# A change to a kernel

A Trainium2 kernel in Tile. Each change is traced through the code before it is run; then its result is given, and at the end why.

## The inputs

From the reference program:

~~~python
kernel_name = 'mk_xattn_seq_d2_seqx_r4_306c3e'
~~~

The reference program's inputs, by name, type and shape:

~~~text
x: float32 [128, 128, 256]
ctx_1024: float32 [128, 128, 256]
L0_xattn_ln1_g: float32 [256]
L0_xattn_ln1_b: float32 [256]
L0_xattn_sa_wq: float32 [256, 256]
L0_xattn_sa_bq: float32 [256]
L0_xattn_sa_wk: float32 [256, 256]
L0_xattn_sa_bk: float32 [256]
L0_xattn_sa_wv: float32 [256, 256]
L0_xattn_sa_bv: float32 [256]
L0_xattn_sa_wo: float32 [256, 256]
L0_xattn_sa_bo: float32 [256]
L0_xattn_ln2_g: float32 [256]
L0_xattn_ln2_b: float32 [256]
L0_xattn_ca_wq: float32 [256, 256]
L0_xattn_ca_bq: float32 [256]
L0_xattn_ca_wk: float32 [256, 256]
L0_xattn_ca_bk: float32 [256]
L0_xattn_ca_wv: float32 [256, 256]
L0_xattn_ca_bv: float32 [256]
L0_xattn_ca_wo: float32 [256, 256]
L0_xattn_ca_bo: float32 [256]
L0_xattn_ln3_g: float32 [256]
L0_xattn_ln3_b: float32 [256]
L0_xattn_fc1_w: float32 [256, 1024]
L0_xattn_fc1_b: float32 [1024]
L0_xattn_fc2_w: float32 [1024, 256]
L0_xattn_fc2_b: float32 [256]
L1_xattn_trans_W: float32 [512, 256]
L1_xattn_trans_b: float32 [256]
~~~

## The kernel

This version passes the check below. Lines that stand in the diff are not repeated here, as marked.

~~~python
from contextlib import ExitStack
import numpy as np
import concourse.bass as bass
import concourse.tile as tile
from concourse import mybir
from concourse._compat import with_exitstack
F32 = mybir.dt.float32
F32R = mybir.dt.float32r
BF16 = mybir.dt.bfloat16
F16 = mybir.dt.float16
AF = mybir.ActivationFunctionType
ALU = mybir.AluOpType
AX = mybir.AxisListType
P = 128
E = 256
H = 16
HD = 16
FF = 1024
EPS = 1e-5
G = 2
# ... lines 21 to 26 stand in the diff
    x_d, c_d = a["x"], a["ctx_1024"]
    NB = x_d.shape[0]
# ... lines 29 to 34 stand in the diff
    nc.sync.dma_start(ident, a["ident"])
    ident16 = cp.tile([P, P], BF16, name="ident16")
    nc.vector.tensor_copy(ident16, ident)
    ctab = cp.tile([P, P], F32, name="ctab")
    stab = cp.tile([P, P], F32, name="stab")
    ntab = cp.tile([P, P], F32, name="ntab")
    nc.sync.dma_start(ctab, a["rope_cos"])
    nc.sync.dma_start(stab, a["rope_sin"])
    nc.vector.tensor_scalar(ntab, stab, -1.0, None, ALU.mult)
    mhalf = cp.tile([P, G], F32, name="mhalf")
# ... lines 45 to 56 stand in the diff
        return t
# ... lines 58 to 185 stand in the diff
            nc.vector.bn_aggr(mv[:, b], st[:, b])
        nc.gpsimd.tensor_scalar(rs, mv[:, :, 1], EPS, None, ALU.add)
        nc.gpsimd.tensor_tensor(rs, rs, mhalf, ALU.pow)
        for b in range(G):
            nc.vector.tensor_scalar(xn[:, b], t[:, b], mv[:, b, 0:1], rs[:, b : b + 1], ALU.subtract, ALU.mult)
# ... lines 191 to 207 stand in the diff
            nc.vector.scalar_tensor_tensor(t1[:, m].rearrange("p (g t) -> p g t", g=G), src, bm, bc(ctab), ALU.add, ALU.mult)
            nc.vector.scalar_tensor_tensor(
# ... lines 210 to 309 stand in the diff
                [(aT[0][:, k, b * P : (b + 1) * P], aT[1][:, k, b * P : (b + 1) * P]) for k in range(2)],
# ... lines 311 to 348 stand in the diff
                    pf[:, m2, :],
# ... lines 350 to 395 stand in the diff
                po[:, b, :],
                [(x3T[0][:, k, bs], x3T[1][:, k, bs]) for k in range(2)] + [(tT[0][:, k, bs], tT[1][:, k, bs]) for k in range(2)],
# ... lines 398 to 409 stand in the diff
    "ln3_g", "ln3_b", "fc1_w", "fc1_b", "fc2_w", "fc2_b", "W", "b",
]
def _full(name):
    if name in ("x", "ctx_1024"):
        return name
    if name in ("W", "b"):
        return f"L1_xattn_trans_{name}"
    return f"L0_xattn_{name}"
def _constants():
    inv = (1.0 / 10000.0 ** (np.arange(0, HD, 2, dtype=np.float32) / np.float32(HD))).astype(np.float32)
    f = np.outer(np.arange(P, dtype=np.float32), inv).astype(np.float32)
    cos = np.repeat(np.cos(f).T.astype(np.float32), H, axis=0)
    sin = np.repeat(np.sin(f).T.astype(np.float32), H, axis=0)
    return {
        "ident": np.eye(P, dtype=np.float32),
        "rope_cos": np.ascontiguousarray(cos),
        "rope_sin": np.ascontiguousarray(sin),
    }
def kernel(**inputs):
    import concourse.bacc as _bacc
    from concourse.bass_utils import run_bass_kernel_spmd as _run
    nc = _bacc.Bacc("TRN2", target_bir_lowering=False, num_devices=1)
    arrays, args = {}, {}
    data = {n: np.ascontiguousarray(inputs[_full(n)]) for n in _INS}
    data.update(_constants())
    for name, arr in data.items():
        arrays[f"in_{name}_dram"] = arr
# ... lines 437 to 443 stand in the diff
~~~

## The check

Each version is built for the chip and then run in the instruction-level simulator with its race detector on. The run must end, and the outputs must be finite and agree with the reference within bounds. A version can fail by a data race, a semaphore race, a deadlock, NaN or inf, wrong values, a read of memory that it has not written, or a refusal by the build. The simulator fills memory that was never written with NaN and refuses most reads of bytes that still belong to an earlier tile. Tile gives a tile its slot at its first write; tiles of one tag take their slots in the order in which the code first writes them, while other ready work may be reordered; a deadlock over slots is found when the kernel is built.

## Change 1, to the kernel above

~~~diff
--- before.py
+++ after.py
@@ -21,6 +21,14 @@
 T = G * P
 NV = 49
 BIG = -1.0e30
+PB = {"s1": 1, "s2": 1, "av": 1, "pA": 1, "pC": 1, "pE": 2, "pF": 1}
+PTAG = {"A": "pA", "C": "pC", "E": "pE", "G": "pF", "F": "pF"}
+NBUF = {
+    "fA": 1, "fC": 2, "fE": 1, "fF": 2, "xnA": 1, "xnC": 1, "xnE": 1, "th": 1, "at0": 1, "at1": 1,
+    "t1A": 1, "t2A": 1, "t1C": 1, "t2C": 1, "partsA": 1, "partsC": 1,
+    "p": 3, "ph": 3, "pl": 3, "g": 2, "xt": 5, "ctC": 1, "ctF": 1, "st": 3, "v": 6,
+}
+SP = {"c": (0.0, 0.5), "f": (0.0, 0.5), "e": (0.5, 1.0), "a": (0.5, 1.0)}
 @with_exitstack
 def xattn_kernel(ctx: ExitStack, tc: tile.TileContext, a: dict, out: bass.AP):
     nc = tc.nc
@@ -29,6 +37,7 @@
     NG = NB // G
     cp = ctx.enter_context(tc.tile_pool(name="cp", bufs=1))
     wk = ctx.enter_context(tc.tile_pool(name="wk", bufs=2))
+    sp = ctx.enter_context(tc.tile_pool(name="sp", bufs=3))
     dr = ctx.enter_context(tc.tile_pool(name="dr", bufs=3, space=bass.MemoryType.DRAM))
     ps = ctx.enter_context(tc.tile_pool(name="ps", bufs=2, space=bass.MemoryType.PSUM))
     ident = cp.tile([P, P], F32, name="ident")
@@ -45,12 +54,14 @@
     nc.vector.memset(mhalf, -0.5)
     ones3 = cp.tile([3, P], BF16, name="ones3")
     nc.vector.memset(ones3, 1.0)
-    zero = cp.tile([P, 4, P], BF16, name="zero")
+    zero = wk.tile([P, P], BF16, name="zero", tag="ph", bufs=NBUF["ph"])
     nc.vector.memset(zero, 0.0)
-    mask_qk = cp.tile([P, 4, P], BF16, name="mask_qk")
-    mask_kq = cp.tile([P, 4, P], BF16, name="mask_kq")
-    nc.gpsimd.affine_select(mask_qk, zero, [[0, 4], [-1, P]], ALU.is_ge, BIG, base=0, channel_multiplier=1)
-    nc.gpsimd.affine_select(mask_kq, zero, [[0, 4], [1, P]], ALU.is_ge, BIG, base=0, channel_multiplier=-1)
+    mask_qk = cp.tile([P, P], BF16, name="mask_qk")
+    mask_kq = cp.tile([P, P], BF16, name="mask_kq")
+    nc.gpsimd.affine_select(mask_qk, zero, [[-1, P]], ALU.is_ge, BIG, base=0, channel_multiplier=1)
+    nc.gpsimd.affine_select(mask_kq, zero, [[1, P]], ALU.is_ge, BIG, base=0, channel_multiplier=-1)
+    mask_qk4 = mask_qk.rearrange("p (o t) -> p o t", o=1).broadcast_to((P, 4, P))
+    mask_kq4 = mask_kq.rearrange("p (o t) -> p o t", o=1).broadcast_to((P, 4, P))
     def col(name, src, n):
         t = cp.tile([P, n], F32, name=name)
         nc.sync.dma_start(t, src.rearrange("(k p) -> p k", p=P), allow_slow_non_contiguous=True)
@@ -58,128 +69,134 @@
     g1, b1 = col("g1", a["ln1_g"], 2), col("b1", a["ln1_b"], 2)
     g2, b2 = col("g2", a["ln2_g"], 2), col("b2", a["ln2_b"], 2)
     g3, b3 = col("g3", a["ln3_g"], 2), col("b3", a["ln3_b"], 2)
-    def load_w(src, k, n):
-        w = wk.tile([P, k, n], F32, name="wraw", tag="gh", bufs=1)
-        nc.sync.dma_start(w, src.rearrange("(k p) n -> p k n", p=P))
-        return w
-    def permuted(w):
-        wp = wk.tile([P, 2, E], F32, name="wp", tag="fl", bufs=3)
-        for k in range(2):
-            for m in range(2):
-                nc.vector.tensor_copy(
-                    wp[:, k, m * P : (m + 1) * P].rearrange("p (i h) -> p i h", i=8),
-                    w[:, k, :].rearrange("p (h m i) -> p m i h", h=H, m=2)[:, m],
-                )
-        return wp
-    def split_w(name, w, k, n, g=None, scale=None):
-        hi = cp.tile([P, k, n], F32R, name=f"{name}_h")
-        lo = cp.tile([P, k, n], F32R, name=f"{name}_l")
-        sc = w
-        if g is not None or scale is not None:
-            sc = wk.tile([P, k, n], F32, name="wsc", tag="gl", bufs=1)
-            for i in range(k):
-                nc.vector.tensor_scalar(
-                    sc[:, i], w[:, i], 1.0 if g is None else g[:, i : i + 1], scale or 1.0, ALU.mult, ALU.mult
-                )
-        nc.scalar.copy(hi, sc)
-        nc.vector.tensor_tensor(lo, sc, hi.bitcast(F32), ALU.subtract)
-        return hi, lo
-    def bias_cols(name, src_ap, w, n, lnb, scale, perm):
-        nt = n // P
-        bt = cp.tile([P, nt], F32, name=f"{name}_b")
-        if perm:
-            v = src_ap.rearrange("(h m i o) -> m i h o", h=H, m=2, o=1)
-            for m in range(2):
-                for i in range(8):
-                    nc.sync.dma_start(bt[i * 16 : (i + 1) * 16, m : m + 1], v[m, i], allow_slow_non_contiguous=True)
-        else:
-            nc.sync.dma_start(bt, src_ap.rearrange("(k p) -> p k", p=P), allow_slow_non_contiguous=True)
-        if lnb is not None:
-            acc = ps.tile([P, 512], F32, name="mm")
-            for m in range(nt):
-                for k in range(2):
-                    lhsT = w[:, k, m * P : (m + 1) * P]
-                    nc.tensor.matmul(acc[:, m : m + 1], lhsT, lnb[:, k : k + 1], start=(k == 0), stop=(k == 1))
-            nc.vector.tensor_tensor(bt, bt, acc[:, :nt], ALU.add)
-        if scale is not None:
-            nc.vector.tensor_scalar(bt, bt, scale, None, ALU.mult)
-        return bt
     def row_parts(name, src_row):
         n = src_row.shape[-1]
         parts = cp.tile([3, n], BF16, name=f"{name}_p")
         r = src_row
         for i in range(3):
-            p = wk.tile([1, n], BF16, name=f"{name}_p{i}", tag="ph")
+            p = wk.tile([1, n], BF16, name=f"{name}_p{i}", tag="ph", bufs=NBUF["ph"])
             nc.vector.tensor_copy(p, r)
             nc.sync.dma_start(parts[i : i + 1, :], p)
             if i < 2:
-                r2 = wk.tile([1, n], F32, name=f"{name}_r{i}", tag="tm", bufs=3)
+                r2 = wk.tile([1, n], F32, name=f"{name}_r{i}", tag="xnA", bufs=NBUF["xnA"])
                 nc.vector.tensor_tensor(r2, r, p, ALU.subtract)
                 r = r2
         return parts
     def row(name, src):
-        t = wk.tile([1, src.shape[0]], F32, name=name, tag="xt")
+        t = wk.tile([1, src.shape[0]], F32, name=name, tag="xt", bufs=NBUF["xt"])
         nc.sync.dma_start(t, src.rearrange("(o n) -> o n", o=1))
         return t
+    def sb(tag, shape, dtype, name):
+        return wk.tile(shape, dtype, name=name, tag=tag, bufs=NBUF[tag])
+    def pb(sg, shape, dtype=F32, name="mm"):
+        tag = PTAG.get(sg, sg)
+        return ps.tile(shape, dtype, name=name, tag=tag, bufs=PB[tag])
     W, B = {}, {}
-    for pre, g, b in (("sa", g1, b1), ("ca", g2, b2)):
-        for n in "qkv":
-            ln = pre == "sa" or n == "q"
-            w = load_w(a[f"{pre}_w{n}"], 2, E)
-            qk = n != "v"
-            scale = HD ** -0.5 if n == "q" else None
-            if qk:
-                w = permuted(w)
-            W[pre + n] = split_w(pre + n, w, 2, E, g if ln else None, scale)
-            B[pre + n] = bias_cols(pre + n, a[f"{pre}_b{n}"], w, E, b if ln else None, scale, qk)
-        w = load_w(a[f"{pre}_wo"], 2, E)
-        W[pre + "o"] = split_w(pre + "o", w, 2, E)
-        acc = ps.tile([P, 512], F32, name="mm")
-        for k in range(2):
-            nc.tensor.matmul(acc[:1, :E], B[pre + "v"][:, k : k + 1], w[:, k, :], start=(k == 0), stop=(k == 1))
-        bo = row(pre + "bo", a[f"{pre}_bo"])
-        nc.vector.tensor_tensor(bo, bo, acc[:1, :E], ALU.add)
-        B[pre + "o"] = row_parts(pre + "bo", bo)
-    w = load_w(a["fc1_w"], 2, FF)
-    W["f1"] = split_w("f1", w, 2, FF, g3)
-    B["f1"] = bias_cols("f1", a["fc1_b"], w, FF, b3, None, False)
-    w = load_w(a["fc2_w"], 8, E)
-    W["f2"] = split_w("f2", w, 8, E)
+    def prepare(name, src, kt, n, g=None, perm=False, scale=None, bias=None, lnb=None, row_bias=None):
+        hi = cp.tile([P, kt, n], F32R, name=f"{name}_h")
+        lo = cp.tile([P, kt, n], F32R, name=f"{name}_l")
+        nt = n // P
+        if bias is not None and row_bias is None:
+            bt = cp.tile([P, nt], F32, name=f"{name}_b")
+            if perm:
+                v = bias.rearrange("(h m i o) -> m i h o", h=H, m=2, o=1)
+                for m in range(2):
+                    for i in range(8):
+                        nc.sync.dma_start(bt[i * 16 : (i + 1) * 16, m : m + 1], v[m, i], allow_slow_non_contiguous=True)
+            else:
+                nc.sync.dma_start(bt, bias.rearrange("(k p) -> p k", p=P), allow_slow_non_contiguous=True)
+        acc = None
+        if lnb is not None or row_bias is not None:
+            acc = pb("E", [P, 512])
+        cw = min(n, 512)
+        for k in range(kt):
+            for c in range(0, n, cw):
+                raw = wk.tile([P, cw], F32, name="raw", tag="p", bufs=NBUF["p"])
+                nc.sync.dma_start(raw, src[k * P : (k + 1) * P, c : c + cw])
+                if perm:
+                    wp = wk.tile([P, cw], F32, name="wp", tag="t2C", bufs=NBUF["t2C"])
+                    for m in range(2):
+                        nc.vector.tensor_copy(
+                            wp[:, m * P : (m + 1) * P].rearrange("p (i h) -> p i h", i=8),
+                            raw.rearrange("p (h m i) -> p m i h", h=H, m=2)[:, m],
+                        )
+                    raw = wp
+                if lnb is not None:
+                    for m in range(cw // P):
+                        mc = k * nt + c // P + m
+                        nc.tensor.matmul(
+                            acc[:, mc : mc + 1], raw[:, m * P : (m + 1) * P], lnb[:, k : k + 1],
+                            start=True, stop=True,
+                        )
+                if row_bias is not None:
+                    nc.tensor.matmul(acc[:1, :n], row_bias[:, k : k + 1], raw, start=(k == 0), stop=(k == kt - 1))
+                sc = raw
+                if g is not None or scale is not None:
+                    sc = wk.tile([P, cw], F32, name="wsc", tag="gh", bufs=NBUF["g"])
+                    nc.vector.tensor_scalar(
+                        sc, raw, 1.0 if g is None else g[:, k : k + 1], scale or 1.0, ALU.mult, ALU.mult
+                    )
+                nc.scalar.copy(hi[:, k, c : c + cw], sc)
+                nc.vector.tensor_tensor(lo[:, k, c : c + cw], sc, hi[:, k, c : c + cw].bitcast(F32), ALU.subtract)
+        W[name] = (hi, lo)
+        if row_bias is not None:
+            r = row(name + "_r", bias)
+            nc.vector.tensor_tensor(r, r, acc[:1, :n], ALU.add)
+            B[name] = row_parts(name, r)
+        elif bias is not None:
+            if lnb is not None:
+                for k in range(kt):
+                    nc.vector.tensor_tensor(bt, bt, acc[:, k * nt : (k + 1) * nt], ALU.add)
+            if scale is not None:
+                nc.vector.tensor_scalar(bt, bt, scale, None, ALU.mult)
+            B[name] = bt
+    QS = HD ** -0.5
+    prepare("saq", a["sa_wq"], 2, E, g1, True, QS, a["sa_bq"], b1)
+    prepare("sak", a["sa_wk"], 2, E, g1, True, None, a["sa_bk"], b1)
+    prepare("sav", a["sa_wv"], 2, E, g1, False, None, a["sa_bv"], b1)
+    prepare("cak", a["ca_wk"], 2, E, None, True, None, a["ca_bk"])
+    prepare("cav", a["ca_wv"], 2, E, None, False, None, a["ca_bv"])
+    prepare("sao", a["sa_wo"], 2, E, bias=a["sa_bo"], row_bias=B["sav"])
+    prepare("caq", a["ca_wq"], 2, E, g2, True, QS, a["ca_bq"], b2)
+    prepare("cao", a["ca_wo"], 2, E, bias=a["ca_bo"], row_bias=B["cav"])
+    prepare("f1", a["fc1_w"], 2, FF, g3, False, None, a["fc1_b"], b3)
+    prepare("f2", a["fc2_w"], 8, E)
     B["f2"] = row_parts("f2b", row("f2r", a["fc2_b"]))
-    w = load_w(a["W"], 4, E)
-    W["t"] = split_w("t", w, 4, E)
+    prepare("t", a["W"], 4, E)
     B["t"] = row_parts("tb", row("tr", a["b"]))
-    NST = 2
-    qst = [cp.tile([98, H, T], BF16, name=f"qst{i}") for i in range(NST)]
-    kst = [cp.tile([98, H, T], BF16, name=f"kst{i}") for i in range(NST)]
-    vst = [cp.tile([P, G, H, NV], BF16, name=f"vst{i}") for i in range(NST)]
+    NST, NVT = NBUF["st"], NBUF["v"]
+    qst = [cp.tile([98, H, P], BF16, name=f"qst{i}") for i in range(NST)]
+    kst = [cp.tile([98, H, P], BF16, name=f"kst{i}") for i in range(NST)]
+    vst = [cp.tile([P, H, NV], BF16, name=f"vst{i}") for i in range(NVT)]
     for i in range(NST):
         nc.gpsimd.memset(kst[i][96:98], -1.0)
-        nc.gpsimd.memset(vst[i][:, :, :, 48:49], 1.0)
+    for i in range(NVT):
+        nc.gpsimd.memset(vst[i][:, :, 48:49], 1.0)
     def mm3(o, lh, rh, first=True, last=True):
         seq = []
         for (xh, xl), (yh, yl) in zip(lh, rh):
             seq += [(xh, yh), (xh, yl), (xl, yh)]
         for i, (x, y) in enumerate(seq):
-            nc.tensor.matmul(o, x, y, start=first and i == 0, stop=last and i == len(seq) - 1)
-    def split_T(name, psum, n):
-        tg, nb = ("c", 2) if name == "cT" else ("f", 3)
-        hi = wk.tile([P, 2, n], F32R, name=f"{name}h", tag=f"{tg}h", bufs=nb)
-        lo = wk.tile([P, 2, n], F32R, name=f"{name}l", tag=f"{tg}l", bufs=nb)
+            nc.tensor.matmul(
+                o, x, y, start=first and i == 0, stop=last and i == len(seq) - 1, skip_group_check=not first
+            )
+    def split_T(sg, name, psum, n):
+        hi = wk.tile([P, 2, n], F32R, name=f"{name}h", tag=f"fh{sg}", bufs=NBUF[f"f{sg}"])
+        lo = wk.tile([P, 2, n], F32R, name=f"{name}l", tag=f"fl{sg}", bufs=NBUF[f"f{sg}"])
         nc.scalar.copy(hi, psum)
         nc.vector.tensor_tensor(lo, psum, hi.bitcast(F32), ALU.subtract)
         return hi, lo
-    def to_fm(name, t):
-        pt = ps.tile([P, 2, T], F32, name="tr", bufs=1)
+    def to_fm(sg, name, t):
+        pt = pb(sg, [P, 2, T], name="tr")
         for b in range(G):
             for k in range(2):
                 nc.tensor.transpose(pt[:, k, b * P : (b + 1) * P], t[:, b, k * P : (k + 1) * P], ident)
-        return split_T(name, pt, T)
-    def layernorm(t):
-        st = wk.tile([P, G, 6], F32, name="st")
-        mv = wk.tile([P, G, 2], F32, name="mv")
-        rs = wk.tile([P, G], F32, name="rs")
-        xn = wk.tile([P, G, E], F32, name="xn", tag="tm", bufs=3)
+        return split_T(sg, name, pt, T)
+    def layernorm(sg, t):
+        st = sp.tile([P, G, 6], F32, name="st", tag=f"st{sg}", bufs=2)
+        mv = sp.tile([P, G, 2], F32, name="mv", tag=f"mv{sg}", bufs=2)
+        rs = sp.tile([P, G], F32, name="rs", tag=f"rs{sg}", bufs=2)
+        xn = sb(f"xn{sg}", [P, G, E], F32, "xn")
         for b in range(G):
             nc.vector.bn_stats(st[:, b], t[:, b])
         for b in range(G):
@@ -191,17 +208,17 @@
         return xn
     def bc(tab):
         return tab.rearrange("p (o t) -> p o t", o=1).broadcast_to((P, G, P))
-    def project_qk(xT, w, bias, st, which):
+    def project_qk(sg, xT, w, bias, which):
         wh, wl = w
-        pq = ps.tile([P, 2, T], F32, name="mm")
+        pq = pb(sg, [P, 2, T])
         for m in range(2):
             mm3(
                 pq[:, m, :],
                 [(wh[:, k, m * P : (m + 1) * P], wl[:, k, m * P : (m + 1) * P]) for k in range(2)],
                 [(xT[0][:, k, :], xT[1][:, k, :]) for k in range(2)],
             )
-        t1 = wk.tile([P, 2, T], F32, name="t1")
-        t2 = wk.tile([P, 2, T], F32, name="t2")
+        t1 = sb(f"t1{sg}", [P, 2, T], F32, "t1")
+        t2 = sb(f"t2{sg}", [P, 2, T], F32, "t2")
         for m in range(2):
             src = pq[:, m, :].rearrange("p (g t) -> p g t", g=G)
             bm = bias[:, m : m + 1]
@@ -210,100 +227,107 @@
                 t2[:, 1 - m].rearrange("p (g t) -> p g t", g=G), src, bm, bc(stab if m == 0 else ntab), ALU.add, ALU.mult
             )
         nc.gpsimd.tensor_tensor(t1, t1, t2, ALU.add)
-        parts = wk.tile([P, 3, 2, T], BF16, name="parts", bufs=1)
+        parts = sb(f"parts{sg}", [P, 3, 2, T], BF16, "parts")
         nc.scalar.copy(parts[:, 0], t1)
         nc.gpsimd.tensor_tensor(t2, t1, parts[:, 0], ALU.subtract)
         nc.scalar.copy(parts[:, 1], t2)
         nc.gpsimd.tensor_tensor(parts[:, 2], t2, parts[:, 1], ALU.subtract)
-        d = dr.tile([48, H, T], BF16, name="qkd")
+        d = dr.tile([48, H, T], BF16, name=f"d{which}{sg}", bufs=3)
         nc.sync.dma_start(
             d.rearrange("(s i) h t -> (i h) s t", i=8),
             parts.rearrange("p s m t -> p (s m) t"),
         )
-        dv = d.rearrange("r h t -> r (h t)")
-        sv = st.rearrange("r h t -> r (h t)")
-        if which == "q":
-            nc.sync.dma_start(sv[0:48], dv)
-            nc.sync.dma_start(sv[48:80], dv[0:32])
-            nc.sync.dma_start(sv[80:96], dv[0:16])
-        else:
-            d3 = dv.rearrange("(o r) x -> o r x", o=1)
-            nc.sync.dma_start(sv[0:48], d3[:, 0:16].broadcast_to((3, 16, H * T)))
-            nc.sync.dma_start(sv[48:80], d3[:, 16:32].broadcast_to((2, 16, H * T)))
-            nc.sync.dma_start(sv[80:96], dv[32:48])
-    def project_v(xT, w, v):
-        pv = ps.tile([P, G, E], F32, name="mm")
+        return d
+    def restack(n, b, dq, dk):
+        q, k = qst[n % NST], kst[n % NST]
+        bs = slice(b * P, (b + 1) * P)
+        nc.sync.dma_start(q[0:48], dq[:, :, bs])
+        nc.sync.dma_start(q[48:80], dq[0:32, :, bs])
+        nc.sync.dma_start(q[80:96], dq[0:16, :, bs])
+        for lo, hi, src, rpt in ((0, 48, 0, 3), (48, 80, 16, 2), (80, 96, 32, 1)):
+            for i in range(rpt):
+                nc.sync.dma_start(k[lo + i * 16 : lo + i * 16 + 16], dk[src : src + 16, :, bs])
+    def project_v(sg, xT, w, n):
+        pv = pb(sg, [P, G, E])
         for b in range(G):
             mm3(
                 pv[:, b, :],
                 [(xT[0][:, k, b * P : (b + 1) * P], xT[1][:, k, b * P : (b + 1) * P]) for k in range(2)],
                 [(w[0][:, k, :], w[1][:, k, :]) for k in range(2)],
             )
-        pvh = pv.rearrange("p g (h d) -> p (g h) d", h=H)
-        vv = v.rearrange("p g h n -> p (g h) n")
-        r = wk.tile([P, G * H, HD], F32, name="vr", tag="t2")
-        nc.scalar.copy(vv[:, :, 0:16], pvh)
-        nc.vector.tensor_tensor(r, pvh, vv[:, :, 0:16], ALU.subtract)
-        nc.scalar.copy(vv[:, :, 16:32], r)
-        nc.gpsimd.tensor_tensor(vv[:, :, 32:48], r, vv[:, :, 16:32], ALU.subtract)
-    def attention(b, q, k, v, causal, at):
-        bs = slice(b * P, (b + 1) * P)
-        mx = wk.tile([P, H], F32, name="mx")
+        pvh = pv.rearrange("p g (h d) -> p g h d", h=H)
+        r = sb(f"t2{sg}", [P, G, H, HD], F32, "vr")
+        for b in range(G):
+            v = vst[(n + b) % NVT]
+            nc.scalar.copy(v[:, :, 0:16], pvh[:, b])
+            nc.vector.tensor_tensor(r[:, b], pvh[:, b], v[:, :, 0:16], ALU.subtract)
+            nc.scalar.copy(v[:, :, 16:32], r[:, b])
+            nc.gpsimd.tensor_tensor(v[:, :, 32:48], r[:, b], v[:, :, 16:32], ALU.subtract)
+    def pass1(n, causal):
+        q, k = qst[n % NST], kst[n % NST]
+        mx = sp.tile([P, H], F32, name="mx")
         for hg in range(4):
-            s1 = ps.tile([P, 4, P], F32, name="s1", bufs=1)
+            s1 = pb("s1", [P, 4, P], name="s1")
             if causal:
-                nc.tensor.matmul(s1, ident16, mask_qk, start=True, stop=False, skip_group_check=True)
+                nc.tensor.matmul(s1, ident16, mask_qk4, start=True, stop=False, skip_group_check=True)
             for j in range(4):
                 h = hg * 4 + j
                 nc.tensor.matmul(
-                    s1[:, j], q[0:96, h, bs], k[0:96, h, bs], start=not causal, stop=True, skip_group_check=True
+                    s1[:, j], q[0:96, h], k[0:96, h], start=not causal, stop=True, skip_group_check=True
                 )
             nc.vector.tensor_reduce(mx[:, hg * 4 : hg * 4 + 4], s1, AX.X, ALU.max)
-        mp = wk.tile([P, 2, H], BF16, name="mp")
-        nc.vector.tensor_copy(mp[:, 0], mx)
-        nc.vector.tensor_tensor(mp[:, 1], mx, mp[:, 0], ALU.subtract)
-        pm = ps.tile([2 * H, P], BF16, name="tr", bufs=1)
-        nc.tensor.transpose(pm, mp.rearrange("p s h -> p (s h)"), ident16)
-        mt = wk.tile([2 * H, P], BF16, name="mt")
-        nc.scalar.copy(mt, pm)
-        for s in range(2):
-            nc.sync.dma_start(q[96 + s : 97 + s, :, bs], mt[s * H : (s + 1) * H, :])
-        for half in range(2):
-            av = ps.tile([P, 8, 64], F32, name="av", bufs=1)
-            for hq in range(2):
-                hg = half * 2 + hq
-                s2 = ps.tile([P, 4, P], F32, name="s2", bufs=2)
-                if causal:
-                    nc.tensor.matmul(s2, ident16, mask_kq, start=True, stop=False, skip_group_check=True)
-                for j in range(4):
-                    h = hg * 4 + j
-                    nc.tensor.matmul(s2[:, j], k[:, h, bs], q[:, h, bs], start=not causal, stop=True, skip_group_check=True)
-                p = wk.tile([P, 4, P], F32, name="p")
-                nc.scalar.activation(p, s2, AF.Exp)
-                ph = wk.tile([P, 4, P], F16, name="ph")
-                pl = wk.tile([P, 4, P], F16, name="pl")
-                nc.vector.tensor_copy(ph, p)
-                nc.gpsimd.tensor_tensor(pl, p, ph, ALU.subtract)
-                for j in range(4):
-                    h = hg * 4 + j
-                    o = av[:, hq * 4 + j, :NV]
-                    nc.tensor.matmul(o, ph[:, j], v[:, b, h, :], start=True, stop=False, skip_group_check=True)
-                    nc.tensor.matmul(o, pl[:, j], v[:, b, h, :], start=False, stop=True, skip_group_check=True)
-            rc = wk.tile([P, 8, 1], F32, name="rc")
-            sm = wk.tile([P, 8, HD], F32, name="sm")
-            nc.vector.reciprocal(rc, av[:, :, 48:49])
-            nc.vector.tensor_reduce(sm, av[:, :, 0:48].rearrange("p h (s d) -> p h d s", s=3), AX.X, ALU.add)
-            nc.vector.tensor_tensor(
-                at[:, b, half * 128 : half * 128 + 128].rearrange("p (h d) -> p h d", h=8),
-                sm,
-                rc.broadcast_to((P, 8, HD)),
-                ALU.mult,
-            )
+            if hg == 3:
+                mp = sp.tile([P, 2, H], BF16, name="mp")
+                nc.vector.tensor_copy(mp[:, 0], mx)
+                nc.vector.tensor_tensor(mp[:, 1], mx, mp[:, 0], ALU.subtract)
+                pm = pb("s1", [2 * H, P], BF16, "pm")
+                nc.tensor.transpose(pm, mp.rearrange("p s h -> p (s h)"), ident16)
+                mt = sp.tile([2 * H, P], BF16, name="mt")
+                nc.scalar.copy(mt, pm)
+                for s in range(2):
+                    nc.sync.dma_start(q[96 + s : 97 + s], mt[s * H : (s + 1) * H, :])
+            yield
+    def pass2(n, causal, at):
+        q, k, v = qst[n % NST], kst[n % NST], vst[n % NVT]
+        av = None
+        for hg in range(4):
+            half, hq = hg // 2, hg % 2
+            if hq == 0:
+                av = ps.tile([P, 8, 64], F32, name="av", bufs=PB["av"])
+            s2 = pb("s2", [P, 4, P], name="s2")
+            if causal:
+                nc.tensor.matmul(s2, ident16, mask_kq4, start=True, stop=False, skip_group_check=True)
+            for j in range(4):
+                h = hg * 4 + j
+                nc.tensor.matmul(s2[:, j], k[:, h], q[:, h], start=not causal, stop=True, skip_group_check=True)
+            p = wk.tile([P, 4, P], F32, name="p", bufs=NBUF["p"])
+            nc.scalar.activation(p, s2, AF.Exp)
+            ph = wk.tile([P, 4, P], F16, name="ph", bufs=NBUF["ph"])
+            pl = wk.tile([P, 4, P], F16, name="pl", bufs=NBUF["pl"])
+            nc.scalar.activation(ph, s2, AF.Exp)
+            nc.gpsimd.tensor_tensor(pl, p, ph, ALU.subtract)
+            for j in range(4):
+                h = hg * 4 + j
+                o = av[:, hq * 4 + j, :NV]
+                nc.tensor.matmul(o, ph[:, j], v[:, h], start=True, stop=False, skip_group_check=True)
+                nc.tensor.matmul(o, pl[:, j], v[:, h], start=False, stop=True, skip_group_check=True)
+            if hq == 1:
+                rc = sp.tile([P, 8, 1], F32, name="rc")
+                sm = wk.tile([P, 8, HD], F32, name="sm", bufs=3)
+                nc.vector.reciprocal(rc, av[:, :, 48:49])
+                nc.vector.tensor_reduce(sm, av[:, :, 0:48].rearrange("p h (s d) -> p h d s", s=3), AX.X, ALU.add)
+                nc.vector.tensor_tensor(
+                    at[:, half * 128 : half * 128 + 128].rearrange("p (h d) -> p h d", h=8),
+                    sm,
+                    rc.broadcast_to((P, 8, HD)),
+                    ALU.mult,
+                )
+            yield
     def tm_out(o, lhs, rhs, bias):
         mm3(o, lhs, rhs, True, False)
         nc.tensor.matmul(o, ones3, bias, start=False, stop=True)
-    def add_out(xin, aT, w, bias, name):
-        po = ps.tile([P, G, E], F32, name="mm")
+    def add_out(sg, x, aT, w, bias):
+        po = pb(sg, [P, G, E])
         for b in range(G):
             tm_out(
                 po[:, b, :],
@@ -311,38 +335,53 @@
                 [(w[0][:, k, :], w[1][:, k, :]) for k in range(2)],
                 bias,
             )
-        xo = wk.tile([P, G, E], F32, name=name, bufs=2 if name == "x1" else 1)
-        nc.vector.tensor_tensor(xo, po, xin, ALU.add)
-        return xo
-    def group(g):
-        sl = slice(g * G, (g + 1) * G)
-        xt = wk.tile([P, G, E], F32, name="xt")
-        ct = wk.tile([P, G, E], F32, name="ct")
-        nc.sync.dma_start(xt, x_d[sl].rearrange("g p e -> p g e"))
-        nc.sync.dma_start(ct, c_d[sl].rearrange("g p e -> p g e"))
-        xT = to_fm("xT", layernorm(xt))
-        project_qk(xT, W["saq"], B["saq"], qst[0], "q")
-        project_qk(xT, W["sak"], B["sak"], kst[0], "k")
-        project_v(xT, W["sav"], vst[0])
-        cT = to_fm("cT", ct)
-        project_qk(cT, W["cak"], B["cak"], kst[1], "k")
-        project_v(cT, W["cav"], vst[1])
-        at = wk.tile([P, G, E], F32, name="at", tag="tm", bufs=3)
-        for b in range(G):
-            attention(b, qst[0], kst[0], vst[0], True, at)
-        x1 = add_out(xt, to_fm("aT", at), W["sao"], B["sao"], "x1")
-        xT = to_fm("xT", layernorm(x1))
-        project_qk(xT, W["caq"], B["caq"], qst[1], "q")
-        at = wk.tile([P, G, E], F32, name="at", tag="tm", bufs=3)
-        for b in range(G):
-            attention(b, qst[1], kst[1], vst[1], False, at)
-        x2 = add_out(x1, to_fm("aT", at), W["cao"], B["cao"], "x2")
-        xT = to_fm("xT", layernorm(x2))
-        gh = wk.tile([P, 8, T], F32R, name="gh", bufs=1)
-        gl = wk.tile([P, 8, T], F32R, name="gl", bufs=1)
+        nc.vector.tensor_tensor(x, po, x, ALU.add)
+    S = {}
+    def load_x(g):
+        t = wk.tile([P, G, E], F32, name="xt", bufs=NBUF["xt"])
+        nc.sync.dma_start(t, x_d[g * G : (g + 1) * G].rearrange("g p e -> p g e"))
+        S["x", g] = t
+    def load_c(sg, g):
+        t = sb(f"ct{sg}", [P, G, E], F32, "ct")
+        nc.sync.dma_start(t, c_d[g * G : (g + 1) * G].rearrange("g p e -> p g e"))
+        return t
+    def unit_of(g, c):
+        return 4 * g + 2 if c == 0 else 4 * (g + 2)
+    def stage_a(g):
+        xT = to_fm("A", "xT", layernorm("A", S["x", g]))
+        yield 0.5
+        dq = project_qk("A", xT, W["saq"], B["saq"], "q")
+        yield 1.3
+        dk = project_qk("A", xT, W["sak"], B["sak"], "k")
+        S["qk", g, 0] = dq, dk
+        yield 1.3
+        project_v("A", xT, W["sav"], unit_of(g, 0))
+        yield 1.3
+    def stage_c(g):
+        ct = load_c("C", g)
+        x = S["x", g]
+        add_out("C", x, to_fm("C", "aT", S.pop(("at", g, 0))), W["sao"], B["sao"])
+        yield 1.8
+        cT = to_fm("C", "cT", ct)
+        yield 0.5
+        dk = project_qk("C", cT, W["cak"], B["cak"], "k")
+        yield 1.3
+        xT = to_fm("C", "xT", layernorm("C", x))
+        yield 0.5
+        project_v("C", cT, W["cav"], unit_of(g, 1))
+        yield 1.3
+        dq = project_qk("C", xT, W["caq"], B["caq"], "q")
+        S["qk", g, 1] = dq, dk
+        yield 1.3
+    def stage_e(g):
+        x = S["x", g]
+        add_out("E", x, to_fm("E", "aT", S.pop(("at", g, 1))), W["cao"], B["cao"])
+        yield 1.8
+        xT = to_fm("E", "xT", layernorm("E", x))
+        yield 0.5
+        ga = wk.tile([P, 8, T], F32, name="ga", bufs=1)
         for mp in range(4):
-            pf = ps.tile([P, 2, T], F32, name="mm")
-            ga = wk.tile([P, 2, T], F32, name="ga")
+            pf = pb("E", [P, 2, T])
             for m2 in range(2):
                 m = mp * 2 + m2
                 mm3(
@@ -350,46 +389,62 @@
                     [(W["f1"][0][:, k, m * P : (m + 1) * P], W["f1"][1][:, k, m * P : (m + 1) * P]) for k in range(2)],
                     [(xT[0][:, k, :], xT[1][:, k, :]) for k in range(2)],
                 )
-                nc.scalar.activation(ga[:, m2], pf[:, m2, :], AF.Gelu_apprx_tanh, bias=B["f1"][:, m : m + 1])
-            ms = slice(mp * 2, mp * 2 + 2)
-            nc.vector.tensor_copy(gh[:, ms], ga)
-            nc.gpsimd.tensor_tensor(gl[:, ms], ga, gh[:, ms].bitcast(F32), ALU.subtract)
-        po = ps.tile([P, G, E], F32, name="mm")
-        for b in range(G):
-            tm_out(
-                po[:, b, :],
-                [(gh[:, k, b * P : (b + 1) * P], gl[:, k, b * P : (b + 1) * P]) for k in range(8)],
-                [(W["f2"][0][:, k, :], W["f2"][1][:, k, :]) for k in range(8)],
-                B["f2"],
-            )
-        x3 = wk.tile([P, G, E], F32, name="x3")
-        nc.vector.tensor_tensor(x3, po, x2, ALU.add)
-        x3T = to_fm("x3T", x3)
-        sc = ps.tile([P, G, P], F32, name="mm")
+                nc.scalar.activation(ga[:, m], pf[:, m2, :], AF.Identity, bias=B["f1"][:, m : m + 1])
+            yield 1.3
+        nc.scalar.activation(ga, ga, AF.Gelu_apprx_tanh)
+        S["ga", g] = ga
+    def stage_e2(g):
+        ga, x = S.pop(("ga", g)), S["x", g]
+        po = pb("G", [P, G, E])
+        bias = B["f2"].rearrange("p (o e) -> p o e", o=1).broadcast_to((3, G, E))
+        nc.tensor.matmul(po, ones3, bias, start=True, stop=False, skip_group_check=True)
+        for mp in range(4):
+            gh = wk.tile([P, 2, T], F32R, name="gh", bufs=NBUF["g"])
+            gl = wk.tile([P, 2, T], F32R, name="gl", bufs=NBUF["g"])
+            gm = ga[:, mp * 2 : mp * 2 + 2]
+            nc.vector.tensor_copy(gh, gm)
+            nc.gpsimd.tensor_tensor(gl, gm, gh.bitcast(F32), ALU.subtract)
+            for b in range(G):
+                bs = slice(b * P, (b + 1) * P)
+                for k2 in range(2):
+                    k = mp * 2 + k2
+                    mm3(po[:, b, :], [(gh[:, k2, bs], gl[:, k2, bs])], [(W["f2"][0][:, k, :], W["f2"][1][:, k, :])], False, b == G - 1 and k == 7)
+            yield 1.3
+        nc.vector.tensor_tensor(x, po, x, ALU.add)
+        yield 0.2
+    def stage_f(g):
+        ct, x3 = load_c("F", g), S.pop(("x", g))
+        cT = to_fm("F", "cT", ct)
+        x3T = to_fm("F", "x3T", x3)
+        yield 1.0
+        sc = pb("F", [P, G, P], name="sc")
         for b in range(G):
             bs = slice(b * P, (b + 1) * P)
             mm3(sc[:, b], [(x3T[0][:, k, bs], x3T[1][:, k, bs]) for k in range(2)], [(cT[0][:, k, bs], cT[1][:, k, bs]) for k in range(2)])
-        nm = wk.tile([P, G], F32, name="nm")
+        nm = sp.tile([P, G], F32, name="nm")
         nc.vector.tensor_reduce(nm, sc, AX.X, ALU.max, negate=True)
-        p1 = wk.tile([P, G, P], F32, name="p1", bufs=1)
-        su = wk.tile([P, G], F32, name="su")
+        p1 = wk.tile([P, G, P], F32, name="p1", tag="th", bufs=NBUF["th"])
+        su = sp.tile([P, G], F32, name="su")
         for b in range(G):
             nc.scalar.activation(p1[:, b], sc[:, b], AF.Exp, bias=nm[:, b : b + 1], accum_out=su[:, b : b + 1])
-        ru = wk.tile([P, G], F32, name="ru")
+        ru = sp.tile([P, G], F32, name="ru")
         nc.vector.reciprocal(ru, su)
         for b in range(G):
             nc.vector.tensor_scalar(p1[:, b], p1[:, b], ru[:, b : b + 1], None, ALU.mult)
-        pt = ps.tile([P, G, P], F32, name="tr", bufs=1)
+        yield 1.3
+        pt = pb("F", [P, G, P], name="pt")
         for b in range(G):
             nc.tensor.transpose(pt[:, b], p1[:, b], ident)
         pT = wk.tile([P, G, P], F32, name="pT", bufs=1)
         nc.scalar.copy(pT, pt)
-        ti = ps.tile([P, 2, T], F32, name="mm")
+        yield 0.2
+        ti = pb("F", [P, 2, T], name="ti")
         for b in range(G):
             for k in range(2):
                 nc.tensor.matmul(ti[:, k, b * P : (b + 1) * P], ct[:, b, k * P : (k + 1) * P], pT[:, b], start=True, stop=True)
-        tT = split_T("tT", ti, T)
-        po = ps.tile([P, G, E], F32, name="mm")
+        tT = split_T("F", "tT", ti, T)
+        yield 0.9
+        po = pb("F", [P, G, E])
         for b in range(G):
             bs = slice(b * P, (b + 1) * P)
             tm_out(
@@ -398,12 +453,83 @@
                 [(W["t"][0][:, k, :], W["t"][1][:, k, :]) for k in range(4)],
                 B["t"],
             )
-        th = wk.tile([P, G, E], F32, name="th", tag="tm", bufs=3)
+        th = sb("th", [P, G, E], F32, "th")
         nc.scalar.activation(th, po, AF.Tanh)
         nc.gpsimd.tensor_tensor(th, th, x3, ALU.add)
-        nc.sync.dma_start(out[sl].rearrange("g p e -> p g e"), th)
-    for g in range(NG):
-        group(g)
+        nc.sync.dma_start(out[g * G : (g + 1) * G].rearrange("g p e -> p g e"), th)
+        yield 2.7
+    def stream(items):
+        for st, g in items:
+            if 0 <= g < NG:
+                yield from st(g)
+    class Thread:
+        def __init__(self, start, end, items):
+            self.gen = stream(items)
+            self.start, self.end = start, end
+            self.total = sum(COST[st.__name__] for st, g in items if 0 <= g < NG)
+            self.done = 0.0
+        def run(self, t):
+            frac = min(1.0, max(0.0, (t - self.start) / (self.end - self.start)))
+            while self.done < frac * self.total - 1e-6 and self.pull():
+                pass
+            while frac >= 1.0 and self.pull():
+                pass
+        def pull(self):
+            c = next(self.gen, None)
+            if c is None:
+                return False
+            self.done += c
+            return True
+    COST = {"stage_a": 4.4, "stage_e2": 5.4, "stage_f": 6.1, "stage_c": 6.7, "stage_e": 7.5}
+    def unit(n):
+        s, u = divmod(n, 4)
+        return (s - 2, 1, u) if u < 2 else (s, 0, u - 2)
+    def live(n):
+        return n >= 0 and 0 <= unit(n)[0] < NG
+    load_x(0)
+    for _ in stage_a(0):
+        pass
+    stacked = 0
+    for s in range(NG + 3):
+        if s + 1 < NG:
+            load_x(s + 1)
+        threads = [
+            Thread(*SP["c"], [(stage_c, s - 1)]),
+            Thread(*SP["f"], [(stage_e2, s - 3), (stage_f, s - 3)]),
+            Thread(*SP["e"], [(stage_e, s - 2)]),
+            Thread(*SP["a"], [(stage_a, s + 1)]),
+        ]
+        for u in range(4):
+            n = 4 * s + u
+            g1 = g2 = iter(())
+            for i in range(5):
+                while stacked < n + NST:
+                    if live(stacked):
+                        g, c, b = unit(stacked)
+                        if ("qk", g, c) not in S:
+                            break
+                        restack(stacked, b, *S["qk", g, c])
+                    stacked += 1
+                if i == 4:
+                    break
+                if i == 0:
+                    if live(n):
+                        g, c, b = unit(n)
+                        if b == 0:
+                            S["at", g, c] = sb(f"at{c}", [P, G, E], F32, "at")
+                        g2 = pass2(n, c == 0, S["at", g, c][:, b])
+                    if live(n + 1):
+                        assert stacked > n + 1
+                        g1 = pass1(n + 1, unit(n + 1)[1] == 0)
+                next(g2, None)
+                if i < 2:
+                    next(g1, None)
+                    next(g1, None)
+                for t in threads:
+                    t.run((u * 4 + i + 1) / 16)
+            for it in (g1, g2):
+                for _ in it:
+                    pass
 _INS = [
     "x", "ctx_1024", "ln1_g", "ln1_b", "sa_wq", "sa_bq", "sa_wk", "sa_bk", "sa_wv", "sa_bv", "sa_wo", "sa_bo",
     "ln2_g", "ln2_b", "ca_wq", "ca_bq", "ca_wk", "ca_bk", "ca_wv", "ca_bv", "ca_wo", "ca_bo",
@@ -437,7 +563,7 @@
         args[name] = nc.dram_tensor(f"in_{name}_dram", arr.shape, mybir.dt.from_np(arr.dtype), kind="ExternalInput").ap()
     shape = data["x"].shape
     o = nc.dram_tensor("out_0_dram", shape, F32, kind="ExternalOutput").ap()
-    with tile.TileContext(nc) as tc:
+    with tile.TileContext(nc, schedule_with_timeline_sim=True) as tc:
         xattn_kernel(tc, args, o)
     r = _run(nc, [arrays], core_ids=[0])
     return r.results[0]["out_0_dram"]
~~~

### Trace

1. Hunks in order.
- Constants: `PB` gives 1+1+1+1+1+2+1 = 8 PSUM slots; `NBUF` gives SBUF slot counts per tag.
- New pool `sp`, bufs 3.
- `zero` moves to tag `ph`; the masks shrink to `[P, P]` with step-0 broadcast views.
- `row_parts`: `p` on tag `ph` (3 slots); `r2` moves from tag `tm` (3 slots) to tag `xnA` (1 slot). `row` stays on `xt` (5 slots).
- `prepare` replaces `load_w`, `permuted`, `split_w`, `bias_cols`; tags `p`, `t2C`, `gh`, PSUM `pE`.
- `qst`, `kst` become 3 tiles per batch row, `vst` 6.
- `mm3` gains `skip_group_check`; `split_T`, `to_fm`, `layernorm`, `project_qk`, `project_v` get per-stage tags.
- `restack` is split off; `attention` becomes `pass1` and `pass2`; `ph` now comes from a second Exp.
- `add_out` updates `x` in place; `group` becomes stage generators with an interleaving driver.
- `TileContext` gains `schedule_with_timeline_sim=True`.

2. PSUM count. Every tile is at most 2 KiB per partition: `[P,2,256]` fp32 = 2048 B, `[P,4,128]` = 2048 B, `av` `[P,8,64]` = 2048 B. `pm` now shares `s1`. Eight slots fill the eight banks that the Trainium skill, "PSUM — Partial Sum Buffer", gives per partition. It fits exactly.

3. `zero` on tag `ph`. It is written by `memset` and read by two `affine_select` calls, then released. The first `p` tiles in `row_parts` have two other slots in any case. The masks enter as moving operands with a step of 0 in a free dimension, and dim 0 remains the partition. Whether the builder accepts that for `matmul` the Trainium skill does not say; it stays an open risk for a refusal.

4. `prepare` with `lnb`, for `saq`: `nt`=2, `cw`=256, `mc` = 0,1 for k=0 and 2,3 for k=1. Each matmul has `start=True, stop=True` on its own column. Does a later start damage an earlier column? It clears written-bits and leaves the data, and nothing accumulates afterwards. The reads `acc[:, 0:2]` and `acc[:, 2:4]` cover the written columns. For `f1`: `nt`=8, c = 0 and 512, `mc` runs 0..7 and 8..15; the reads match. With `row_bias`, `acc[:1, :256]` is one group over k=0,1, with no other start in that bank. `wp` has one slot: the k=1 tile needs the readers of the k=0 tile to finish, and none of them depends on k=1.

5. `row_parts`, first reached from `prepare("sao", ...)` at `B[name] = row_parts(name, r)`. The lines:
`r2 = wk.tile([1, n], F32, name=f"{name}_r{i}", tag="xnA", bufs=NBUF["xnA"])`
`nc.vector.tensor_tensor(r2, r, p, ALU.subtract)`
`r = r2`
with `"xnA": 1`.
- i=0: `r` is `sao_r` on tag `xt`. `p0` is written from it. `sao_r0` takes the single `xnA` slot at its subtract, and `r` becomes `sao_r0`.
- i=1: `tensor_copy(p1, sao_r0)` reads it. A new tile `sao_r1` is made on `xnA`; the subtract writes `sao_r1` and reads `sao_r0`.
- i=2: `tensor_copy(p2, sao_r1)`, no new `r2`.

6. Can `sao_r1` get a slot at i=1? It gets one at its first write, which is the i=1 subtract. The only slot belongs to `sao_r0`, whose release depends on all its accessors. One of them is that same subtract, which takes `sao_r0` as input. The instruction waits for a release that waits for the instruction. `name` differs between the two tiles, but the explicit `tag="xnA"` puts both on one slot set. The other user of the tag, `sb("xnA", ...)` in `layernorm`, passes the same `NBUF["xnA"]` = 1, so nothing raises the count. The removed line had `tag="tm", bufs=3`, which gave the two live tiles separate slots. No order of instructions breaks this cycle. It repeats for `cao`, `f2b` and `tb`.

7. What hangs on it: `B["sao"]` rows 2 of `parts` never arrive, and every `xn` of stage A is written later on tag `xnA`, so `stage_a(0)` cannot pass its layernorm either.

8. Driver indices, briefly. `unit_of(g,0)` = 4g+2, and `unit(4g+2)` = (g,0,0). `unit_of(g,1)` = 4g+8, and `unit(4g+8)` = (g,1,0). They agree. `pass1(2)` is issued at n=1; at n=0 the restack loop runs `stacked` to 3 and restacks unit 2 from `S["qk",0,0]`, set by the prologue `stage_a(0)`. The assert `stacked > n+1` holds at n=1 (4 > 2). At s=1, `stage_c(0)` runs in t ≤ 0.5, so `S["qk",0,1]` exists by n=5, ahead of `pass1(8)` at n=7. `stage_a(1)` finishes in s=0, before unit 6.

9. Reuse of `qst[n % 3]`. Unit n+2 is restacked at the start of trip n into the slot of unit n−1, whose `pass2` was drained at the end of trip n−1. Rows 96:98 of `q` are written by `pass1(n)` in trip n−1, before `pass2(n)` reads them; rows 96:98 of `k` come from the memset.

10. Reuse of `vst[n % 6]`. In step s, `stage_c(s−1)` writes units 4s+4 and 4s+5, the slots of 4s−2 and 4s−1, already consumed. `stage_a(s+1)` writes 4s+6 and 4s+7, the slots of 4s and 4s+1; it runs at t > 0.5, from u=2, after both were consumed.

11. `stage_e2`. One `start=True` matmul writes the bias over the whole bank, then all `mm3` calls add with `start` false. `pF` has one slot, and `stage_f` follows `stage_e2` in the same thread, after the add that reads `po`. `at0` is popped by `stage_c` at the start of step s and rewritten at u=2; `at1` is written at u=0,1 and popped from u=2. `xt`: `load_x(s+1)` meets groups s−3..s live, five tiles in five slots. `fF` has two slots: `cT` and `x3T` hold them, and `tT` takes the slot of `cT` after the `sc` matmuls, while `ti` reads `ct`, not `cT`. These close.

12. The SBUF total cannot be formed exactly, because parts of the pool setup and the padding of the small tiles are not printed; tiles were shrunk and shared with evident aim at fitting. A refusal for space, or over the step-0 matmul operands, remains possible but is not shown by the printed lines.

13. Weighing. The cycle of steps 5 and 6 is certain on every schedule: one instruction needs a one-slot tag for both its input and its output. It lies in the weight preparation and is found when the kernel is built, ahead of any simulated access. A refusal raised during tracing (steps 3 and 12) could come earlier but is only possible. The forecast is a deadlock over the `xnA` slot in `row_parts`.

Verdict before the run: it deadlocks (chance of passing: 3 in 100).

### Result

The version deadlocked.

~~~text
DeadlockException: Deadlock detected!
Tile s1_646 (needed by I-647, InstMatmult from kernel.py::272) is waiting for a slot of tag 's1' (without tag= or offset=, a tile's tag is its name) of pool 'ps' (bufs=1); all of that tag's slots are held by s1_639.
Tile s2_761 (needed by I-762, InstMatmult from kernel.py::299) is waiting for a slot of tag 's2' (without tag= or offset=, a tile's tag is its name) of pool 'ps' (bufs=1); all of that tag's slots are held by s2_678.
Tile sao_r1_287 (needed by I-288, InstTensorTensor from kernel.py::82) is waiting for a slot of tag 'xnA' of pool 'wk' (bufs=1); all of that tag's slots are held by sao_r0_282.
Tile xt_996 (needed by I-997, InstDMACopy from kernel.py::342) is waiting for a slot of tag 'xt' (without tag= or offset=, a tile's tag is its name) of pool 'wk' (bufs=5); all of that tag's slots are held by cao_r_350, f2r_448, tr_482, xt_519, xt_618.
Tile ct_1604 (needed by I-1605, InstDMACopy from kernel.py::346) is waiting for a slot of tag 'ctC' of pool 'wk' (bufs=1); all of that tag's slots are held by ct_1007.
Tile ct_3742 (needed by I-3743, InstDMACopy from kernel.py::346) is waiting for a slot of tag 'ctF' of pool 'wk' (bufs=1); all of that tag's slots are held by ct_2705.
If the tiles on a line above must be live at the same time, raise bufs= for their tag or give some of them another tag.
  line 566, in kernel: with tile.TileContext(nc, schedule_with_timeline_sim=True) as tc:
~~~

## Trying a fix

Steps 5 and 6 found it: the message's `sao_r1_287`, needed by I-288 at line 82, waits for tag `xnA` (bufs=1), held by `sao_r0_282`, its own input. A repair must avoid two live remainders; subtracting in place needs no slot, and cures all four `row_parts` calls.

~~~diff
--- before.py
+++ after.py
@@ -79,7 +79,5 @@
             nc.sync.dma_start(parts[i : i + 1, :], p)
             if i < 2:
-                r2 = wk.tile([1, n], F32, name=f"{name}_r{i}", tag="xnA", bufs=NBUF["xnA"])
-                nc.vector.tensor_tensor(r2, r, p, ALU.subtract)
-                r = r2
+                nc.vector.tensor_tensor(r, r, p, ALU.subtract)
         return parts
     def row(name, src):
~~~

The remainder stays in the row's own `xt` tile, which nothing else reads, so no instruction needs one slot for input and output. The subtract has equal element positions and no new buffer. The five `xt` slots are held somewhat longer, but their release depends only on the preparation. The other waits listed look like followers. A second deadlock, a space refusal or a numeric fault in the untested pipeline remains the larger risk. Chance of passing: 83 in 100.

The patched version passed the check.

The pass confirms that the `row_parts` cycle stopped the build and that the other listed waits only followed; the patched version was not run on a chip. The patch cures the fault for the check. It gives up the separate remainder tile, so a row holds its `xt` slot longer. "Their release depends only on the preparation" is true of the row tiles alone: `xt_519` and `xt_618` are the groups' inputs, read until `stage_f`. "A repair must avoid two live remainders" is too strict: a tag with two slots for them, as `tm` with `bufs=3` gave in the original, also breaks this cycle.

## Why change 1 failed

A tile's slot is freed after its last accessor, and a new tile takes one at its first write. An instruction that reads one tile of a tag and first writes another therefore needs two slots. The original kernel gave them to the carried remainder with `tag="tm", bufs=3`; the change cut them to one. The exception arises in the build.

On a chip. The build stops while the instructions are being ordered, so no program exists and nothing reaches a chip.

The trace in hindsight. Steps 5 and 6 decided it. Step 7 agrees with the stalled `s1`, `s2` and `xt` lines.

Step 12 is false in saying "parts of the pool setup" are not printed: all five pools, `cp`, `wk`, `sp`, `dr` and `ps`, stand in the diff, and the SBUF sum was skipped partly on that ground.

The patched version differs from the failing one in the remainder of `row_parts` alone. That settles both open doubts, space and the step-0 matmul operands, for the build and the simulator. No second fault was named.

To carry over. When a change moves a tile to another tag or lowers its `bufs`, check loops that carry a tile forward (`r = r2`): an instruction that reads one tile of a tag and first writes another needs at least two slots.
